# A change to a kernel

A Trainium2 kernel in raw Bass. Each change is traced through the code before it is run; then its result is given, and at the end why.

## The inputs

From the reference program:

~~~python
kernel_name = 'mk_gnn_ffn_d4_gnn_r16_c83fb4'
~~~

The reference program's inputs, by name, type and shape:

~~~text
x: float32 [3125, 256]
src: int32 [50000]
dst: int32 [50000]
edge_attr_256: float32 [50000, 256]
L0_gnn_W: float32 [256, 256]
L0_gnn_b: float32 [256]
L0_ffn_Wr: float32 [256, 8]
L0_ffn_W1s: float32 [256, 1024]
L0_ffn_b1s: float32 [1024]
L0_ffn_W2s: float32 [1024, 256]
L0_ffn_b2s: float32 [256]
L0_ffn_W1p: float32 [8, 256, 1024]
L0_ffn_b1p: float32 [8, 1024]
L0_ffn_W2p: float32 [8, 1024, 256]
L0_ffn_b2p: float32 [8, 256]
L1_gnn_W1: float32 [256, 512]
L1_gnn_b1: float32 [512]
L1_gnn_bn_gamma: float32 [512]
L1_gnn_bn_beta: float32 [512]
L1_gnn_W2: float32 [512, 256]
L1_gnn_b2: float32 [256]
L1_gnn_ln_w: float32 [256]
L1_gnn_ln_b: float32 [256]
L1_gnn_gn_w: float32 [256]
L1_gnn_gn_b: float32 [256]
L1_gnn_gn_ms: float32 [256]
L1_ffn_router_w: float32 [32, 256]
L1_ffn_router_b: float32 [32]
L1_ffn_W1: float32 [32, 256, 64]
L1_ffn_b1: float32 [32, 64]
L1_ffn_W2: float32 [32, 64, 256]
L1_ffn_b2: float32 [32, 256]
L2_gnn_W_s: float32 [256, 256]
L2_gnn_W_t: float32 [256, 256]
L2_gnn_W_attn: float32 [1, 256]
L2_gnn_W_fc: float32 [256, 256]
L2_gnn_b_fc: float32 [256]
L2_ffn_gate_w: float32 [256, 16]
L2_ffn_gate_b: float32 [16]
L2_ffn_w1: float32 [16, 256, 512]
L2_ffn_b1: float32 [16, 512]
L2_ffn_w2: float32 [16, 512, 256]
L2_ffn_b2: float32 [16, 256]
L2_ffn_gamma: float32 [256]
L2_ffn_beta: float32 [256]
L3_gnn_W: float32 [256, 256]
L3_gnn_attn_l: float32 [4, 64]
L3_gnn_attn_r: float32 [4, 64]
L3_ffn_W_fx: float32 [256, 512]
L3_ffn_b_fx: float32 [512]
L3_ffn_W_x: float32 [256, 512]
L3_ffn_b_x: float32 [512]
L3_ffn_W_slice: float32 [64, 64]
L3_ffn_b_slice: float32 [64]
L3_ffn_W_q: float32 [64, 64]
L3_ffn_W_k: float32 [64, 64]
L3_ffn_W_v: float32 [64, 64]
L3_ffn_W_out: float32 [512, 256]
L3_ffn_b_out: float32 [256]
L3_ffn_temperature: float32 [1, 8, 1, 1]
~~~

## The kernel

This version passes the check below. Parts that the changes do not touch are left out, as marked.

~~~python
from contextlib import ExitStack
import numpy as np
import concourse.bass as bass
import concourse.mybir as mybir
F32 = mybir.dt.float32
# ... lines 6 to 11 stand in the diff
ENG = mybir.EngineType
N = 3125
D = 256
T = 25
PT = 125
NE = 50000
EC = 400
NTE = 415
NP = 80
EP = 416
BIG = 1.0e30
EPS = 1e-5
class Mark:
# ... lines 25 to 27 left out
    def n(self, count):
        assert 0 < count <= self.total, (count, self.total)
        return self.sem, self.base + count * self.step
# ... lines 31 to 34 left out
    def up(self):
        self.raised += 1
        assert self.raised <= self.total, self.total
        return self.sem, self.step
# ... lines 39 to 41 left out
    def up(self, k):
        return self.marks[k % len(self.marks)].up
    def n(self, k):
        return self.marks[k % len(self.marks)].n(k // len(self.marks) + 1)
# ... lines 46 to 49 left out
    def up(self):
        self.count += 1
        return self.sem, 1
# ... lines 53 to 55 left out
class Kit:
    def __init__(self, nc, ctx, a, out):
# ... lines 58 to 62 left out
        self.bank = [ctx.enter_context(nc.psum_tensor(f"bank{i}", [128, 512], F32)) for i in range(8)]
        self.met = self.semaphore("met")
        self.own_v = Own(self.semaphore("own_v"))
        self.own_a = Own(self.semaphore("own_a"))
        self.n_meet = {"v": 0, "a": 0, "p": 0, "g": 0, "s": 0}
        self.loads = [[self.semaphore(f"load{i}"), 0] for i in range(12)]
# ... lines 69 to 71 left out
        self.ident = self.cst[:, 0:128]
        self.tri = self.cst[:, 128:256]
        self.ones = self.cst[:, 256:384]
        self.iota = self.cst[:, 384:512]
        self.iotaT = self.cst[:, 512:512 + EP]
        self.tokf = sb("tokf", [PT, T])
# ... lines 78 to 96 left out
        self.wb = sb("wb", [128, D])
        self.w_size, self.g_size = 32768, 6144
        self.big = sb("big", [128, self.w_size])
        self.small = sb("small", [128, self.g_size])
# ... lines 101 to 103 left out
        self.tabA = self.dram("tabA", [N, D])
# ... lines 105 to 108 left out
        self.ytabs = [self.dram(f"ytab{i}", [n * 128, D]) for i, n in enumerate((56, 56, 64))]
# ... lines 110 to 113 left out
    def semaphore(self, name):
# ... lines 115 to 122 left out
    def g(self, cols, dt=F32):
        o = self.g_at
        self.g_at += cols
        assert self.g_at <= self.g_size, self.g_at
        x = self.small[:, o:o + cols]
        return x if dt is F32 else x.bitcast(dt)
    def mark(self, total, step=1, keep=False, kind="sig"):
        spare = self.spare[kind]
        phys = spare.pop(0) if spare and not keep else [self.semaphore(kind), 0]
        m = Mark(phys[0], phys[1], total, step)
        phys[1] += total * step
        if not keep:
            self.open.append((kind, phys))
        self.every.append(m)
        return m
    def dma(self, total=1, keep=False, kind="dma"):
        return self.mark(total, 16, keep, kind)
    def ring(self, slots, total, kind="dma", keep=False):
        return Ring([self.dma((total - r + slots - 1) // slots, keep, kind) for r in range(min(slots, total))])
# ... lines 142 to 145 left out
    def ticket(self):
        at = self.loads[self.n_loads % len(self.loads)]
# ... lines 148 to 157 left out
    def xt(self, t):
        return self.X[:, t * D:(t + 1) * D]
    def values(self, etype, ap, hi):
        _, vals = self.nc.values_load_multi_w_load_instructions(
            ap, engines=(etype,), min_val=0, max_val=hi,
            skip_runtime_bounds_check_because="tile numbers are sums of comparisons, bounded by the shapes")
        return list(vals)
def load(s, ticket, dst, src):
    sem, value = ticket
    if value > 16:
        s.wait_ge(sem, value - 16)
    s.dma_start(dst, src).then_inc(sem, 16)
def row_index(ix, k):
    return bass.IndirectOffsetOnAxis(ap=ix[:, k:k + 1], axis=0)
class Offsets:
    def __init__(self, K, etype, table, hi, length=EP):
        self.K, self.etype, self.table, self.hi, self.length = K, etype, table, hi, length
    def at(self, k):
# ... lines 176 to 178 left out
def ln_tile(K, v, t, src, last=None):
# ... lines 180 to 183 left out
    def __init__(self, K, fresh=False):
        self.K = K
        self.var, self.root = (K.mark(1) if fresh else None), K.mark(1)
    def scalar(self, a):
        K = self.K
# ... lines 189 to 193 left out
        K = self.K
# ... lines 195 to 197 left out
def ln_apply(K, v, t, o, src=None):
    return v.tensor_scalar(o, K.xt(t) if src is None else src, K.mv[0:PT, 2 * t:2 * t + 1], K.rs[0:PT, t:t + 1],
                           ALU.subtract, ALU.mult)
class Group:
    def __init__(self, K, n, C, TP, wt, al, slot, row):
        self.K, self.n, self.C, self.TP, self.wt, self.slot, self.row = K, n, C, TP, wt, slot, row
# ... lines 204 to 207 left out
        self.acc, self.tmp, self.pf, self.kf = (al(C) for _ in range(4))
        self.ki, self.pi = al(C, I32), al(C, I32)
        self.totals, self.sums, self.rows = K.mark(1), K.mark(1), K.mark(1)
    def vector(self, v, val):
        K, n, C, TP, own = self.K, self.n, self.C, self.TP, self.K.own_v
        oh, sc, tot, pre, nt, tbe, off, cnt, ci = self.oh, self.sc, self.tot, self.pre, self.nt, self.tbe, self.off, self.cnt, self.ci
        acc, tmp, pf, kf, ki, pi, wt = self.acc, self.tmp, self.pf, self.kf, self.ki, self.pi, self.wt
# ... lines 215 to 287 left out
        K, n, b = self.K, self.n, self.K.bank[7]
# ... lines 289 to 291 left out
class Sort:
    def __init__(self, K):
        self.K = K
# ... lines 295 to 305 left out
        self.keyf, self.othf, self.winf, self.locf, self.tmpf = (W(EC) for _ in range(5))
# ... lines 307 to 313 left out
        self.at = K.w_at, K.g_at
        self.seg_at = K.w_at
        self.groups = []
        for o, (wt, row) in enumerate(((K.wtD, self.rowD[0:PT, :]), (K.wtS, K.rowS[:, :]))):
# ... lines 318 to 326 left out
        K, a = self.K, self.K.a
# ... lines 328 to 338 left out
    def vector(self, v):
        K, own = self.K, self.K.own_v
# ... lines 341 to 344 left out
        kf, of, wf, lf, tf = (q[0:PT, :] for q in (self.keyf, self.othf, self.winf, self.locf, self.tmpf))
# ... lines 346 to 349 left out
        for o, (key, oth, wt, wi) in enumerate(((self.dI, self.sI, K.wtD, K.wiD), (self.sI, self.dI, K.wtS, K.wiS))):
# ... lines 351 to 375 left out
            if o == 0:
                pf, kk = self.groups[0].pf[0:PT, :], self.groups[0].kf[0:PT, :]
# ... lines 378 to 380 left out
                for c in range(EC):
# ... lines 382 to 386 left out
                    if c % 4 == 0 and e < NP:
# ... lines 388 to 390 left out
                        for b, val in enumerate((self.packf, self.eidf)):
                            ins = v.tensor_scalar(self.pl[e % 3][b][0:PT, :], K.iota[0:PT, :], pf[:, e:e + 1], val[0:PT, e:e + 1],
# ... lines 393 to 396 left out
    def tensor(self, p):
        K = self.K
        self.groups[0].tensor(p)
        seg = K.big[0:PT, self.seg_at:self.seg_at + T * EC // 2].bitcast(BF16).rearrange("p (i c) -> p i c", c=EC)
        for c in range(EC):
# ... lines 402 to 404 left out
            if c % 4 == 0 and e < NP:
                p.wait_ge(*self.place.n(e + 1))
                for b in range(2):
                    ins = p.matmul(K.bank[b][:, 0:EP], self.pl[e % 3][b][0:PT, :], self.ptile[e % 3][0:PT, :], start=(e == 0), stop=(e == NP - 1))
                ins.then_inc(*self.placed.up)
        self.groups[1].tensor(p)
    def scalar(self, a):
        K = self.K
        a.wait_ge(*self.placed.all)
        for b in range(2):
            ins = a.activation(self.perm[b], K.bank[b][:, 0:EP], ACT.Copy)
# ... lines 416 to 420 left out
        K = self.K
# ... lines 422 to 431 left out
        self.K, self.sort = K, sort
# ... lines 433 to 435 left out
        K = self.K
# ... lines 437 to 449 left out
        self.K = K
# ... lines 451 to 455 left out
        K = self.K
# ... lines 457 to 462 left out
        K = self.K
# ... lines 464 to 468 left out
    def __init__(self, K, n_stores, fresh=False):
        self.K = K
        self.stats = LnStats(K, fresh)
        self.xn = [K.g(D) for _ in range(2)]
        self.xT = [K.g(2 * 128) for _ in range(2)]
        self.normed, self.flipped, self.turned = K.mark(T), K.mark(T), K.mark(T)
# ... lines 475 to 479 left out
    def transpose(self, p, t):
        K = self.K
        p.wait_ge(*self.normed.n(t + 1))
        if t >= 2:
            p.wait_ge(*self.turned.n(t - 1))
        p.transpose(K.bank[t % 2][:, 0:PT], self.xn[t % 2][0:PT, 0:128], K.ident[0:PT, 0:PT])
        p.transpose(K.bank[t % 2][:, 128:128 + PT], self.xn[t % 2][0:PT, 128:256], K.ident[0:PT, 0:PT]).then_inc(*self.flipped.up)
# ... lines 487 to 501 left out
class L0Project(Project):
    def __init__(self, K, sort):
        self.sort = sort
        K.w_at, K.g_at = sort.at
# ... lines 506 to 508 left out
        super().__init__(K, T, fresh=True)
# ... lines 510 to 512 left out
        self.lo, self.pk = K.W(EP, I32), K.W(EP, I32)
    def sync(self, s):
        K, a = self.K, self.K.a
# ... lines 516 to 524 left out
        K, own = self.K, self.K.own_v
# ... lines 526 to 551 left out
    def tensor(self, p):
        p.wait_ge(*self.sort.copied.all)
        p.wait_ge(*self.t_w)
        for i in range(T + 1):
            if i >= 1:
                t = i - 1
                p.wait_ge(*self.turned.n(t + 1))
# ... lines 559 to 568 left out
class EdgeSum:
    RG, RO, LAG = 8, 4, 3
    def __init__(self, K, acc, edge_rows=None):
        self.K, self.acc, self.edge_rows = K, acc, edge_rows
# ... lines 573 to 575 left out
        self.oneh, self.summed, self.added = K.mark(NTE), K.mark(NTE), K.mark(NTE)
# ... lines 577 to 580 left out
    def gpsimd(self, g):
        K = self.K
        for k in range(NTE):
            if k >= self.RG:
                g.wait_ge(*self.summed.n(k - self.RG + 1))
            g.indirect_dma_start(out=self.gb[k % self.RG], out_offset=None, in_=K.tabA, in_offset=row_index(K.idxD, k)).then_inc(*self.got.up(k))
# ... lines 587 to 593 left out
    def vector(self, v):
        K, acc = self.K, self.acc
        at = Offsets(K, ENG.DVE, K.wiD, 24 * 256)
        for i in range(1, NTE + self.LAG):
            if i <= NTE:
# ... lines 599 to 601 left out
                v.tensor_scalar(self.oh[k % self.RO][:, 0:PT], K.iota[:, 0:PT], K.locD[:, k:k + 1], None, ALU.is_equal).then_inc(*self.oneh.up)
# ... lines 603 to 607 left out
            if i >= self.LAG:
# ... lines 609 to 611 left out
                if k:
                    v.wait_ge(*self.added.n(k))
                v.tensor_tensor(rows, rows, K.bank[k % 4][0:PT, 0:D], ALU.add).then_inc(*self.added.up)
        v.wait_ge(*self.added.all)
# ... lines 616 to 621 left out
    def tensor(self, p):
        for k in range(NTE):
# ... lines 624 to 628 left out
            if k >= 4:
                p.wait_ge(*self.added.n(k - 3))
            p.matmul(self.K.bank[k % 4][0:PT, 0:D], self.oh[k % self.RO][:, 0:PT], self.gb[k % self.RG], start=True, stop=True).then_inc(*self.summed.up)
class L0Out:
    def __init__(self, K, acc, t_b):
        self.K, self.acc, self.t_b = K, acc, t_b
    def vector(self, v):
        K, own = self.K, self.K.own_v
        v.wait_ge(*self.t_b)
        for t in range(T):
            at = self.acc[0:PT, t * D:(t + 1) * D]
            v.scalar_tensor_tensor(out=at, in0=at, scalar=K.dis[0:PT, t:t + 1], in1=K.wb[0:PT, :], op0=ALU.mult, op1=ALU.add).then_inc(*own.up)
            v.wait_ge(*own.all)
            v.scalar_tensor_tensor(out=K.xt(t), in0=at, scalar=0.0, in1=K.xt(t), op0=ALU.max, op1=ALU.add).then_inc(*own.up)
            v.wait_ge(*own.all)
            ln_tile(K, v, t, K.xt(t))
class Moe:
    def __init__(self, K, layer, E, top, F, NT, key, router, rbias, ecols, shared=False, post=None, side=None):
        self.K, self.layer, self.E, self.top, self.F, self.NT, self.ecols, self.shared = K, layer, E, top, F, NT, ecols, shared
        self.key, self.router, self.rbias, self.post, self.side = key, router, rbias, post, side
        g = K.g
        self.hc, self.nch, self.w2off, self.C = min(128, F), (F + 127) // 128, 2 * F, T * top
        C = self.C
        K.w_at, K.g_at = E * ecols, 0
        self.Ew = E - 1 if shared else E
        self.step = max(1, 4096 // ecols)
        self.n_w = (self.Ew + self.step - 1) // self.step
        self.every = max(1, (T - 1) // self.n_w)
        self.rw, self.rb, self.b1, self.b2 = g(2 * E), g(E), g(E * self.nch), g(D)
        self.t_rw, self.t_rb, self.t_b1, self.t_b2 = K.ticket(), K.ticket(), K.ticket(), K.ticket()
        if shared:
            self.ws = K.big[:, (E - 1) * ecols:E * ecols]
            self.b1s = g(8)
            self.t_ws, self.t_b1s, self.t_wb = K.ticket(), K.ticket(), K.ticket()
        self.weights = K.dma(self.n_w + shared, keep=True)
        self.ch, self.wA, self.wB = g(C), g(T), g(T)
        self.wt = g(64)
        self.wi1, self.wi2, self.tix = g(64, I32), g(64, I32), g(64, I32)
        self.si, self.ri = g(C, I32), g(C, I32)
        self.m8, self.i8 = g(T * 8), g(T * 8, U32)
        kept = K.w_at, K.g_at
        self.stats = LnStats(K)
# ... lines 671 to 702 stand in the diff
        self.y_out = K.ring(2, NT)
        K.close()
        K.w_at, K.g_at = (0 if top == 2 else kept[0]), kept[1]
        self.RY = 4 * top
        self.yr = [g(D) for _ in range(self.RY)]
        self.mk, self.mk2 = [g(max(E, 8)) for _ in range(2)], [g(max(E, 8)) for _ in range(2)]
        self.mkT, self.tmp = [g(128) for _ in range(2)], [g(D) for _ in range(2)]
        self.y_in = K.ring(8, C, "gather")
        self.c_mask, self.c_flip, self.c_turn, self.c_bias = (K.mark(T) for _ in range(4))
        self.c_row = K.mark(C)
        if layer == 2:
            self.ycol = K.W(T * D)
        K.close()
    def scores_sync(self, s):
# ... lines 717 to 728 stand in the diff
            i = t // self.every
            if t % self.every == min(1, self.every - 1) and i < self.n_w:
                lo, hi = i * self.step * self.ecols, min((i + 1) * self.step, self.Ew) * self.ecols
                s.dma_start(K.big[:, lo:hi], a[self.key + "w"][:, lo:hi]).then_inc(*self.weights.up)
            if self.side:
                self.side.sync(s, 0)
        if self.shared:
            s.wait_ge(*self.out2.all)
            lo, hi = (E - 1) * self.ecols, E * self.ecols
            s.dma_start(K.big[:, lo:hi], a[self.key + "w"][:, lo:hi]).then_inc(*self.weights.up)
        for t in range(T - 3, T):
            s.wait_ge(*self.x_out.n(t))
    def scores_gpsimd(self, g):
        if self.side:
            for t in range(T):
                self.side.gpsimd(g, 0)
# ... lines 745 to 790 stand in the diff
                            p.wait_ge(*self.gelu[hf].n(t))
                        for j in range(4):
                            f = 4 * hf + j
                            for c in range(2):
# ... lines 795 to 816 stand in the diff
        if self.shared:
# ... lines 818 to 838 stand in the diff
        i83 = self.i8[0:PT, :].rearrange("p (t c) -> p t c", c=8)
        wA, wB, tmpf = self.wA[0:PT, :], self.wB[0:PT, :], self.tmpf
# ... lines 841 to 846 stand in the diff
            v.reciprocal(wA, wA).then_inc(*own.up)
# ... lines 848 to 869 stand in the diff
            a.activation(self.wB[0:PT, :], self.wA[0:PT, :], ACT.Exp).then_inc(*self.ratio.up)
    def group_tensor(self, p):
# ... lines 872 to 892 stand in the diff
                s.wait_ge(*self.e_yc.n(k + 1))
                s.dma_start(K.ytabs[self.layer][k * 128:(k + 1) * 128, :], self.ysb[k % 2]).then_inc(*self.y_out.up(k))
        s.wait_ge(*self.y_out.n(self.NT - 2))
        s.wait_ge(*self.y_out.n(self.NT - 1))
    def expert_vector(self, v):
        K, NT, nh, hc, nch = self.K, self.NT, self.nh, self.hc, self.nch
        late = 4 if nch == 1 else 3
        at = Offsets(K, ENG.DVE, self.wi2, (self.E - 1) * nch, 64)
        v.wait_ge(*self.t_b1)
        for i in range(2, NT + late):
            if nch == 1 and i >= late:
                self.expert_result(v, i - late)
            if i < NT + 2:
                k = i - 2
                off = at.at(k)
                if k >= 2:
                    v.wait_ge(*self.e_act[nh - 1].n(k - 1))
                v.tensor_copy(self.bsel[k % 2][0:hc, 0:nch], self.b1[0:hc, bass.ds(off, nch)]).then_inc(*self.e_bias.up)
                for hf in range(nh):
                    if k >= 2:
                        v.wait_ge(*self.e_hT[hf].n(k - 1))
                    v.wait_ge(*self.e_hid[hf].n(k + 1))
                    v.tensor_copy(self.hb[nh * (k % 2) + hf][:, 0:self.fw], K.bank[2 + hf][:, 0:self.fw]).then_inc(*self.e_copy[hf].up)
            if nch > 1 and i >= late:
# ... lines 917 to 920 left out
        v.wait_ge(*self.e_y.n(k + 1))
        v.tensor_copy(self.ysb[k % 2], self.K.bank[6 + k % 2][:, 0:D]).then_inc(*self.e_yc.up)
    def expert_tensor(self, p):
        K, NT, nh, nch = self.K, self.NT, self.nh, self.nch
        late = 4 if nch == 1 else 3
        at = Offsets(K, ENG.PE, self.wi1, (self.E - 1) * self.ecols, 64)
        where = [None] * NT
        p.wait_ge(*self.weights.all)
        for i in range(NT + late):
            if nch == 1 and i >= late:
                self.expert_second(p, i - late, where)
            if 1 <= i <= NT:
                k = i - 1
# ... lines 934 to 941 stand in the diff
                    nb = min(4, nch)
                    if k:
                        p.wait_ge(*self.e_act[hf].n(k))
                    p.wait_ge(*self.e_copy[hf].n(k + 1))
                    for j in range(nb):
                        m = p.transpose(K.bank[4 + hf][0:self.hc, j * 128:j * 128 + 128], self.hb[nh * (k % 2) + hf][:, j * self.hc:(j + 1) * self.hc], K.ident)
                    m.then_inc(*self.e_hT[hf].up)
            if 2 <= i < NT + 2:
                k = i - 2
                where[k] = at.at(k)
                p.wait_ge(*self.e_turn.n(k + 1))
                for hf in range(nh):
                    if k:
                        p.wait_ge(*self.e_copy[hf].n(k))
                    for c in range(2):
                        m = p.matmul(K.bank[2 + hf][:, 0:self.fw], pair(self.xgT[k % 2], 128)[:, c, :],
                                     K.big[:, bass.ds(where[k] + (c * self.F + hf * 512), self.fw)], start=(c == 0), stop=(c == 1))
                    m.then_inc(*self.e_hid[hf].up)
            if nch > 1 and i >= late:
                self.expert_second(p, i - late, where)
    def expert_second(self, p, k, where):
        K, hc, nch = self.K, self.hc, self.nch
# ... lines 964 to 971 left out
    def expert_scalar(self, a):
        K, NT, nh, nch = self.K, self.NT, self.nh, self.nch
        for i in range(1, NT + 3):
            if i <= NT:
                k = i - 1
                a.wait_ge(*self.e_flip.n(k + 1))
                if k >= 2:
                    a.wait_ge(*self.e_hid[nh - 1].n(k - 1))
                a.activation(pair(self.xgT[k % 2], 128), pair(K.bank[k % 2], 128), ACT.Copy).then_inc(*self.e_turn.up)
            if i >= 3:
                k = i - 3
                a.wait_ge(*self.e_bias.n(k + 1))
                if k >= self.RH:
                    a.wait_ge(*self.e_y.n(k - self.RH + 1))
                for hf in range(nh):
                    a.wait_ge(*self.e_hT[hf].n(k + 1))
                    for j in range(min(4, nch)):
                        f = 4 * hf + j
                        ins = a.activation(self.hT[k % self.RH][0:self.hc, f * 128:(f + 1) * 128], K.bank[4 + hf][0:self.hc, j * 128:j * 128 + 128],
                                           ACT.Gelu if self.layer == 0 else ACT.Relu, bias=self.bsel[k % 2][0:self.hc, f:f + 1])
                    ins.then_inc(*self.e_act[hf].up)
    def combine_gpsimd(self, g):
        K = self.K
# ... lines 995 to 1002 stand in the diff
            if i >= 2:
                t = i - 2
                tp = self.tmp[t % 2][0:PT, :]
                bias = K.bank[2 + t % 2][0:PT, 0:D]
                v.wait_ge(*self.c_bias.n(t + 1))
                v.wait_ge(*self.y_in.n(top * t))
                if top == 2:
                    v.scalar_tensor_tensor(out=tp, in0=self.yr[(2 * t) % self.RY][0:PT, :], scalar=self.wA[0:PT, t:t + 1], in1=bias,
                                           op0=ALU.mult, op1=ALU.add).then_inc(*self.c_row.up)
                    v.wait_ge(*self.c_row.n(2 * t + 1))
                    v.wait_ge(*self.y_in.n(2 * t + 1))
                    v.scalar_tensor_tensor(out=tp, in0=self.yr[(2 * t + 1) % self.RY][0:PT, :], scalar=self.wB[0:PT, t:t + 1], in1=tp,
                                           op0=ALU.mult, op1=ALU.add).then_inc(*self.c_row.up)
                else:
                    v.tensor_tensor(tp, self.yr[t % self.RY][0:PT, :], bias, ALU.add).then_inc(*self.c_row.up)
                v.wait_ge(*self.c_row.n(top * (t + 1)))
                self.post(K, v, self, t, tp)
            if i < T:
# ... lines 1021 to 1023 left out
                if top == 2:
                    v.tensor_scalar(m, K.iota[0:PT, 0:E], self.ch[0:PT, 2 * i:2 * i + 1], self.wA[0:PT, i:i + 1], ALU.is_equal, ALU.mult)
                    v.tensor_scalar(m2, K.iota[0:PT, 0:E], self.ch[0:PT, 2 * i + 1:2 * i + 2], self.wB[0:PT, i:i + 1],
                                    ALU.is_equal, ALU.mult).then_inc(*own.up)
                    v.wait_ge(*own.all)
                    v.tensor_tensor(m, m, m2, ALU.add).then_inc(*self.c_mask.up)
                else:
                    v.tensor_scalar(m, K.iota[0:PT, 0:E], self.ch[0:PT, i:i + 1], None, ALU.is_equal).then_inc(*self.c_mask.up)
        v.wait_ge(*own.all)
    def combine_tensor(self, p):
        K, E = self.K, self.E
        p.wait_ge(*self.t_b2)
        for i in range(T + 1):
            if i >= 1:
                t = i - 1
                p.wait_ge(*self.c_turn.n(t + 1))
                if t >= 2:
                    p.wait_ge(*self.c_row.n(self.top * (t - 1)))
                p.matmul(K.bank[2 + t % 2][0:PT, 0:D], self.mkT[t % 2][0:E, 0:PT], self.b2[0:E, :], start=True, stop=True).then_inc(*self.c_bias.up)
            if i < T:
# ... lines 1044 to 1046 left out
                p.transpose(K.bank[i % 2][0:E, 0:PT], self.mk[i % 2][0:PT, 0:E], K.ident[0:PT, 0:PT]).then_inc(*self.c_flip.up)
    def combine_scalar(self, a):
        K, E = self.K, self.E
        for t in range(T):
# ... lines 1051 to 1053 left out
            a.activation(self.mkT[t % 2][0:E, 0:PT], K.bank[t % 2][0:E, 0:PT], ACT.Copy).then_inc(*self.c_turn.up)
# ... lines 1055 to 1096 left out
def post_add(K, v, moe, t, tp):
    v.tensor_tensor(K.xt(t), K.xt(t), tp, ALU.add).then_inc(*K.own_v.up)
    v.wait_ge(*K.own_v.all)
    ln_tile(K, v, t, K.xt(t))
def post_relu(K, v, moe, t, tp):
    v.scalar_tensor_tensor(out=K.xt(t), in0=tp, scalar=0.0, in1=K.xt(t), op0=ALU.max, op1=ALU.add).then_inc(*K.own_v.up)
    v.wait_ge(*K.own_v.all)
    ln_tile(K, v, t, K.xt(t))
def post_norm(K, v, moe, t, tp):
    o = moe.ycol[0:PT, t * D:(t + 1) * D]
    ln_apply(K, v, t, o).then_inc(*K.own_v.up)
    v.wait_ge(*K.own_v.all)
    v.tensor_tensor(o, o, tp, ALU.add).then_inc(*K.own_v.up)
    v.wait_ge(*K.own_v.all)
# ... lines 1111 to 1121 left out
class L1Table:
    def __init__(self, K, edges):
        self.K, self.edges = K, edges
        K.w_at = K.g_at = 0
        self.acc, self.h1, self.h2 = K.W(T * D), K.W(4 * N), K.W(2 * N)
        self.stats = LnStats(K)
        self.normed, self.tab = K.mark(1), K.dma()
    def vector(self, v):
        self.stats.vector(v)
        for t in range(T):
            ins = ln_apply(self.K, v, t, self.acc[0:PT, t * D:(t + 1) * D])
# ... lines 1133 to 1144 left out
class L1Mlp:
    CHUNKS = [(i * 500, min(500, N - i * 500)) for i in range(7)]
    def __init__(self, K, tab, source):
        self.K, self.tab, self.source = K, tab, source
        g = K.g
        K.g_at = 0
        self.w1, self.w2, self.vec = g(1024), g(1024), g(24)
        self.t_w1, self.t_w2, self.t_vec = K.ticket(), K.ticket(), K.ticket()
        self.xT = [g(256) for _ in range(2)]
# ... lines 1154 to 1160 left out
        self.flipped, self.turned, self.hid, self.biased = (K.mark(T) for _ in range(4))
# ... lines 1162 to 1174 left out
        K, acc = self.K, self.tab.acc
# ... lines 1176 to 1210 left out
    def scalar(self, a):
        K = self.K
        a.wait_ge(*self.t_vec)
        for t in range(T):
# ... lines 1215 to 1219 left out
            for f in range(4):
                ins = a.activation(self.h1v[:, f, t * PT:(t + 1) * PT], K.bank[2 + t % 2][:, f * 128:f * 128 + PT], ACT.Identity, bias=self.vec[:, f:f + 1])
# ... lines 1222 to 1226 left out
        for c0, cn in self.CHUNKS:
            for f in range(4):
                ins = a.activation(self.h1v[:, f, c0:c0 + cn], self.h1v[:, f, c0:c0 + cn], ACT.Relu, scale=self.b4[:, f:f + 1], bias=self.b4[:, 4 + f:5 + f])
# ... lines 1230 to 1234 left out
        for o in range(2):
            ins = a.activation(self.h2v[:, o, :], self.h2v[:, o, :], ACT.Relu, scale=self.q[2][:, o:o + 1], bias=self.q[3][:, o:o + 1])
        ins.then_inc(*self.final.up)
    def vector(self, v):
        K, own = self.K, self.K.own_v
# ... lines 1240 to 1245 left out
        for f in range(4):
            ins = v.bn_aggr(bmv[:, 2 * f:2 * f + 2], bst[:, f * T * 6:(f + 1) * T * 6])
# ... lines 1248 to 1323 left out
DP = 386
# ... lines 1325 to 1328 left out
        K.w_at = K.g_at = 0
        self.ps, self.pt, self.acc = W(T * DP, BF16), W(T * DP, BF16), W(T * D)
        self.wi2 = [W(EP, I32), W(EP, I32)]
# ... lines 1332 to 1334 left out
        self.raw, self.lo = W(EP, I32), W(EP, I32)
# ... lines 1336 to 1350 left out
        K, a = self.K, self.K.a
# ... lines 1352 to 1360 left out
        K, own = self.K, self.K.own_v
# ... lines 1362 to 1436 left out
class L2Max:
    def __init__(self, K, proj):
        self.K, self.pr = K, proj
        g = K.g
        K.w_at, K.g_at = proj.w_end, 0
# ... lines 1442 to 1452 left out
        K = self.K
# ... lines 1454 to 1458 left out
        K, pr = self.K, self.pr
# ... lines 1460 to 1489 left out
        K, pr = self.K, self.pr
# ... lines 1491 to 1510 left out
    def tensor(self, p):
        K, pr = self.K, self.pr
        at = Offsets(K, ENG.PE, pr.wi2[0], 24 * 2 * DP)
# ... lines 1514 to 1539 left out
        self.K, self.pr = K, proj
        g = K.g
        K.w_at, K.g_at = proj.w_end, 0
# ... lines 1543 to 1550 left out
        K, pr, own = self.K, self.pr, self.K.own_v
# ... lines 1552 to 1602 left out
class L2Sum:
    RB = 7
    def __init__(self, K, proj):
        self.K, self.pr = K, proj
        g = K.g
        K.w_at, K.g_at = proj.w_end, 0
# ... lines 1609 to 1618 left out
        K = self.K
# ... lines 1620 to 1623 left out
    def vector(self, v):
        K, pr = self.K, self.pr
        at = Offsets(K, ENG.DVE, K.wiD, 24 * D)
# ... lines 1627 to 1659 left out
        K = self.K
# ... lines 1661 to 1676 left out
    def tensor(self, p):
        K, pr = self.K, self.pr
        at = Offsets(K, ENG.PE, pr.wi2[1], 24 * 2 * DP)
# ... lines 1680 to 1702 left out
        self.K, self.pr = K, proj
        K.w_at, K.g_at = proj.w_end, 0
        self.mf = K.g(2 * D)
        self.xT = [K.g(256) for _ in range(2)]
        self.t_f, self.t_b = K.ticket(), K.ticket()
        self.flipped, self.turned, self.product, self.out = (K.mark(T) for _ in range(4))
# ... lines 1709 to 1713 left out
        K, own = self.K, self.K.own_v
# ... lines 1715 to 1724 left out
        K, acc = self.K, self.pr.acc
# ... lines 1726 to 1745 left out
        self.K, self.moe = K, moe
# ... lines 1747 to 1755 left out
        K, own = self.K, self.K.own_v
# ... lines 1757 to 1771 left out
AW = D + 4
# ... lines 1773 to 1776 left out
        K.w_at = K.g_at = 0
# ... lines 1778 to 1795 left out
        K, a = self.K, self.K.a
# ... lines 1797 to 1806 left out
        K, own = self.K, self.K.own_v
# ... lines 1808 to 1824 left out
        K = self.K
# ... lines 1826 to 1836 left out
        K = self.K
# ... lines 1838 to 1854 left out
class L3Max:
    def __init__(self, K, proj):
        self.K, self.pr = K, proj
        g = K.g
        K.w_at, K.g_at = proj.w_end, 0
# ... lines 1860 to 1862 left out
        self.oneh, self.spread, self.field, self.top, self.kept = (K.mark(NTE) for _ in range(5))
    def gpsimd(self, g):
        K = self.K
# ... lines 1866 to 1869 left out
    def vector(self, v):
        K, pr = self.K, self.pr
        at = Offsets(K, ENG.DVE, pr.wi4, 24 * 4)
# ... lines 1873 to 1892 left out
    def scalar(self, a):
        K, pr = self.K, self.pr
        for k in range(NTE):
# ... lines 1896 to 1898 left out
            for h in range(4):
                ins = a.activation(self.dg[k % 4][:, h * 128:(h + 1) * 128], K.ident, ACT.Copy, scale=pr.A1[:, 4 * k + h:4 * k + h + 1])
            ins.then_inc(*self.spread.up)
    def tensor(self, p):
        K, pr = self.K, self.pr
# ... lines 1904 to 1913 left out
        self.K, self.pr = K, proj
        K.w_at, K.g_at = proj.w_end, 0
        self.t1 = K.g(T * 4)
    def vector(self, v):
        pr, own = self.pr, self.K.own_v
# ... lines 1919 to 1932 left out
class L3Sum:
    GB, RO, RG = 8, 18, 8
    def __init__(self, K, proj):
        self.K, self.pr = K, proj
        g = K.g
        K.w_at, K.g_at = proj.w_end, 0
# ... lines 1939 to 1945 left out
        (self.oneh, self.flipped, self.turned, self.picked, self.joined, self.weighted, self.summed, self.added) = (K.mark(NTE) for _ in range(8))
        self.taken, self.score, self.expo = (K.mark(self.n_g) for _ in range(3))
    def gpsimd(self, g):
        K = self.K
# ... lines 1950 to 1953 left out
    def vector(self, v):
        K, pr, own, GB = self.K, self.pr, self.K.own_v, self.GB
        at = Offsets(K, ENG.DVE, pr.wiA, 24 * AW)
# ... lines 1957 to 2001 left out
        K, pr, GB = self.K, self.pr, self.GB
# ... lines 2003 to 2019 left out
    def tensor(self, p):
        K, pr, GB = self.K, self.pr, self.GB
        at = Offsets(K, ENG.PE, pr.wi8, 24 * 24)
# ... lines 2023 to 2046 left out
        self.K, self.pr = K, proj
# ... lines 2048 to 2574 left out
def layouts(i):
# ... lines 2576 to 2583 left out
    def experts(w1, w2):
        E_, F_ = w1.shape[0], w1.shape[2]
# ... lines 2586 to 2591 left out
    def b1(b):
        E_, F_ = b.shape
# ... lines 2594 to 2640 left out
~~~

## The check

Each version is built for the chip and then run in the instruction-level simulator with its race detector on. The run must end, and the outputs must be finite and agree with the reference within bounds. A version can fail by a data race, a semaphore race, a deadlock, NaN or inf, wrong values, a read of memory that it has not written, or a refusal by the build. The simulator fills memory that was never written with NaN and refuses most reads of bytes that still belong to an earlier tile.

## Change 1, to the kernel above

~~~diff
--- before.py
+++ after.py
@@ -6,6 +6,7 @@
 I32 = mybir.dt.int32
 U32 = mybir.dt.uint32
 BF16 = mybir.dt.bfloat16
+F16 = mybir.dt.float16
 ALU = mybir.AluOpType
 ACT = mybir.ActivationFunctionType
 AXX = mybir.AxisListType.X
@@ -671,32 +672,35 @@
         self.xn = [g(D) for _ in range(3)]
         self.xT = [g(256) for _ in range(2)]
         self.lg = g(T * E)
+        self.HALF = 13
         if shared:
             self.hsh = [g(8 * 128) for _ in range(2)]
             self.ysh = g(D)
             self.hid, self.gelu = [K.mark(T), K.mark(T)], [K.mark(T), K.mark(T)]
             self.out2, self.added = K.mark(T), K.mark(T)
         self.normed, self.flipped, self.turned = K.mark(T), K.mark(T), K.mark(T)
-        self.logits, self.taken = K.mark(T), K.mark(T)
+        self.logits = K.mark(T)
         self.x_out = K.ring(3, T)
         K.close()
         K.g_at = kept[1]
         self.group = Group(K, E, C, 64, self.wt, g, self.si[0:PT, :], self.ri[0:PT, :])
-        self.tmpf = g(64)
-        self.ohp, self.ohk = [g(128) for _ in range(3)], [g(64) for _ in range(3)]
+        self.tmpf, self.tixt = g(64), g(64)
+        self.iota16 = g(64, F16)
+        self.ohp, self.ohk = [g(64, F16) for _ in range(4)], [g(64, F16) for _ in range(4)]
         self.placed, self.token = K.mark(C), K.mark(C)
         if top == 2:
             self.gap, self.ratio = K.mark(1), K.mark(1)
         K.close()
         K.g_at = kept[1]
         self.nh, self.fw = (F + 511) // 512, min(F, 512)
-        self.xg, self.xgT = [g(D) for _ in range(3)], [g(256) for _ in range(2)]
+        self.RX = 3
+        self.xg, self.xgT = [g(D) for _ in range(self.RX)], [g(256) for _ in range(2)]
         self.hb = [g(self.fw) for _ in range(2 * self.nh)]
         self.RH = 2 if self.nch == 1 else 1
         self.hT = [g(self.nch * 128) for _ in range(self.RH)]
         self.bsel = [g(8) for _ in range(2)]
         self.ysb = [g(D) for _ in range(2)]
-        self.rows_in = K.ring(3, NT, "gather")
+        self.rows_in = K.ring(self.RX, NT, "gather")
         self.e_flip, self.e_turn, self.e_bias = K.mark(NT), K.mark(NT), K.mark(NT)
         self.e_hid, self.e_copy, self.e_hT, self.e_act = ([K.mark(NT) for _ in range(self.nh)] for _ in range(4))
         self.e_y, self.e_yc = K.mark(NT), K.mark(NT)
@@ -717,12 +721,12 @@
         K, a, E = self.K, self.K.a, self.E
         load(s, self.t_rw, self.rw, a[self.router])
         load(s, self.t_rb, self.rb[0:PT, :], a[self.rbias])
-        load(s, self.t_b1, self.b1[0:self.hc, :], a[self.key + "b1"])
-        load(s, self.t_b2, self.b2[0:E, :], a[self.key + "b2"])
         if self.shared:
             load(s, self.t_ws, self.ws, a["L0_ws"])
             load(s, self.t_b1s, self.b1s, a["L0_b1s"])
             load(s, self.t_wb, K.wb[:, :], a["L0_b2s"])
+        load(s, self.t_b1, self.b1[0:self.hc, :], a[self.key + "b1"])
+        load(s, self.t_b2, self.b2[0:E, :], a[self.key + "b2"])
         for t in range(T):
             s.wait_ge(*self.normed.n(t + 1))
             s.dma_start(K.tabA[t * PT:(t + 1) * PT, :], self.xn[t % 3][0:PT, :]).then_inc(*self.x_out.up(t))
@@ -745,46 +749,58 @@
     def scores_vector(self, v):
         K, E = self.K, self.E
         self.stats.vector(v)
-        v.wait_ge(*self.t_rb)
         if self.shared:
             v.wait_ge(*self.t_wb)
         for i in range(T + 3):
-            if i >= 3 and self.shared:
-                t = i - 3
-                v.wait_ge(*self.out2.n(t + 1))
-                v.tensor_tensor(self.ysh[0:PT, :], K.bank[5][0:PT, 0:D], K.wb[0:PT, :], ALU.add).then_inc(*self.added.up)
-                v.wait_ge(*self.added.n(t + 1))
-                v.tensor_tensor(K.xt(t), K.xt(t), self.ysh[0:PT, :], ALU.add).then_inc(*K.own_v.up)
-            if 2 <= i < T + 2:
-                t = i - 2
-                lt, m8 = self.lg[0:PT, t * E:(t + 1) * E], self.m8[0:PT, 8 * t:8 * t + 8]
-                v.wait_ge(*self.logits.n(t + 1))
-                v.tensor_tensor(lt, K.bank[6 + t % 2][0:PT, 0:E], self.rb[0:PT, :], ALU.add).then_inc(*self.taken.up)
-                v.wait_ge(*self.taken.n(t + 1))
-                v.max(out=m8, in_=lt).then_inc(*K.own_v.up)
-                v.wait_ge(*K.own_v.all)
-                v.max_index(out=self.i8[0:PT, 8 * t:8 * t + 8], in_max=m8, in_values=lt).then_inc(*K.own_v.up)
             if i < T:
                 if i >= 3:
                     v.wait_ge(*self.flipped.n(i - 2))
                     v.wait_ge(*self.x_out.n(i - 3))
                 ln_apply(K, v, i, self.xn[i % 3][0:PT, :]).then_inc(*self.normed.up)
-        v.wait_ge(*K.own_v.all)
+            if i >= 3 and self.shared:
+                t = i - 3
+                v.wait_ge(*K.own_v.all)
+                v.wait_ge(*self.out2.n(t + 1))
+                v.tensor_tensor(self.ysh[0:PT, :], K.bank[5][0:PT, 0:D], K.wb[0:PT, :], ALU.add).then_inc(*self.added.up)
+                v.wait_ge(*self.added.n(t + 1))
+                v.tensor_tensor(K.xt(t), K.xt(t), self.ysh[0:PT, :], ALU.add).then_inc(*K.own_v.up)
+            if i == self.HALF + 3:
+                self.choose(v, 0, self.HALF)
+        self.choose(v, self.HALF, T)
+    def choose(self, v, lo, hi):
+        K, E, own = self.K, self.E, self.K.own_v
+        n = hi - lo
+        lg = self.lg[0:PT, lo * E:hi * E].rearrange("p (t e) -> p t e", e=E)
+        if lo == 0:
+            v.wait_ge(*self.t_rb)
+        v.wait_ge(*self.logits.n(hi))
+        v.tensor_tensor(lg, K.bank[6 + (lo > 0)][0:PT, 0:n * E].rearrange("p (t e) -> p t e", e=E),
+                        self.rb[0:PT, :].unsqueeze(1).broadcast_to([PT, n, E]), ALU.add).then_inc(*own.up)
+        v.wait_ge(*own.all)
+        for t in range(lo, hi):
+            v.max(out=self.m8[0:PT, 8 * t:8 * t + 8], in_=self.lg[0:PT, t * E:(t + 1) * E]).then_inc(*own.up)
+        v.wait_ge(*own.all)
+        for t in range(lo, hi):
+            v.max_index(out=self.i8[0:PT, 8 * t:8 * t + 8], in_max=self.m8[0:PT, 8 * t:8 * t + 8],
+                        in_values=self.lg[0:PT, t * E:(t + 1) * E]).then_inc(*own.up)
+        v.wait_ge(*own.all)
+    def scores_flip(self, p, t):
+        K = self.K
+        p.wait_ge(*self.normed.n(t + 1))
+        if t >= 2:
+            p.wait_ge(*self.turned.n(t - 1))
+        p.transpose(K.bank[t % 2][:, 0:PT], self.xn[t % 3][0:PT, 0:128], K.ident[0:PT, 0:PT])
+        p.transpose(K.bank[t % 2][:, 128:128 + PT], self.xn[t % 3][0:PT, 128:256], K.ident[0:PT, 0:PT]).then_inc(*self.flipped.up)
     def scores_tensor(self, p):
         K, E, F = self.K, self.E, self.F
+        self.scores_flip(p, 0)
         p.wait_ge(*self.t_rw)
         if self.shared:
             p.wait_ge(*self.t_ws)
-        for i in range(T + 2):
-            if 1 <= i <= T:
-                t = i - 1
+        for t in range(T + 1):
+            if t < T:
                 xT = pair(self.xT[t % 2], PT)
                 p.wait_ge(*self.turned.n(t + 1))
-                if t >= 2:
-                    p.wait_ge(*self.taken.n(t - 1))
-                for c in range(2):
-                    m = p.matmul(K.bank[6 + t % 2][0:PT, 0:E], xT[:, c, :], self.rw[:, c * E:(c + 1) * E], start=(c == 0), stop=(c == 1))
-                m.then_inc(*self.logits.up)
                 if self.shared:
                     for hf in range(2):
                         if t:
@@ -795,22 +811,22 @@
                                 m = p.matmul(K.bank[3 + hf][:, j * 128:j * 128 + PT], self.ws[:, c * F + f * 128:c * F + f * 128 + 128],
                                              xT[:, c, :], start=(c == 0), stop=(c == 1))
                         m.then_inc(*self.hid[hf].up)
-            if i >= 2 and self.shared:
-                t = i - 2
-                p.wait_ge(*self.gelu[0].n(t + 1))
-                p.wait_ge(*self.gelu[1].n(t + 1))
-                if t:
-                    p.wait_ge(*self.added.n(t))
+                at = t % self.HALF * E
+                for c in range(2):
+                    m = p.matmul(K.bank[6 + t // self.HALF][0:PT, at:at + E], xT[:, c, :], self.rw[:, c * E:(c + 1) * E], start=(c == 0), stop=(c == 1))
+                m.then_inc(*self.logits.up)
+            if t + 1 < T:
+                self.scores_flip(p, t + 1)
+            if t >= 1 and self.shared:
+                u = t - 1
+                p.wait_ge(*self.gelu[0].n(u + 1))
+                p.wait_ge(*self.gelu[1].n(u + 1))
+                if u:
+                    p.wait_ge(*self.added.n(u))
                 for f in range(8):
-                    m = p.matmul(K.bank[5][0:PT, 0:D], self.hsh[t % 2][:, f * 128:f * 128 + PT], self.ws[:, self.w2off + f * D:self.w2off + (f + 1) * D],
+                    m = p.matmul(K.bank[5][0:PT, 0:D], self.hsh[u % 2][:, f * 128:f * 128 + PT], self.ws[:, self.w2off + f * D:self.w2off + (f + 1) * D],
                                  start=(f == 0), stop=(f == 7))
                 m.then_inc(*self.out2.up)
-            if i < T:
-                p.wait_ge(*self.normed.n(i + 1))
-                if i >= 2:
-                    p.wait_ge(*self.turned.n(i - 1))
-                p.transpose(K.bank[i % 2][:, 0:PT], self.xn[i % 3][0:PT, 0:128], K.ident[0:PT, 0:PT])
-                p.transpose(K.bank[i % 2][:, 128:128 + PT], self.xn[i % 3][0:PT, 128:256], K.ident[0:PT, 0:PT]).then_inc(*self.flipped.up)
     def scores_scalar(self, a):
         K = self.K
         self.stats.scalar(a)
@@ -818,21 +834,22 @@
             a.wait_ge(*self.t_b1s)
         for i in range(T + 1):
             if i >= 1 and self.shared:
-                t = i - 1
-                for hf in range(2):
-                    a.wait_ge(*self.hid[hf].n(t + 1))
-                    if t >= 2 and hf == 0:
-                        a.wait_ge(*self.out2.n(t - 1))
-                    for j in range(4):
-                        f = 4 * hf + j
-                        ins = a.activation(self.hsh[t % 2][:, f * 128:f * 128 + PT], K.bank[3 + hf][:, j * 128:j * 128 + PT], ACT.Gelu,
-                                           bias=self.b1s[:, f:f + 1])
-                    ins.then_inc(*self.gelu[hf].up)
+                self.scores_gelu(a, i - 1, 0)
             if i < T:
                 a.wait_ge(*self.flipped.n(i + 1))
                 if i >= 2:
-                    a.wait_ge(*(self.hid[1] if self.shared else self.logits).n(i - 1))
+                    a.wait_ge(*self.logits.n(i - 1))
                 a.activation(pair(self.xT[i % 2], PT), pair(K.bank[i % 2], PT), ACT.Copy).then_inc(*self.turned.up)
+            if i >= 1 and self.shared:
+                self.scores_gelu(a, i - 1, 1)
+    def scores_gelu(self, a, t, hf):
+        a.wait_ge(*self.hid[hf].n(t + 1))
+        if t >= 2 and hf == 0:
+            a.wait_ge(*self.out2.n(t - 1))
+        for j in range(4):
+            f = 4 * hf + j
+            ins = a.activation(self.hsh[t % 2][:, f * 128:f * 128 + PT], self.K.bank[3 + hf][:, j * 128:j * 128 + PT], ACT.Gelu, bias=self.b1s[:, f:f + 1])
+        ins.then_inc(*self.gelu[hf].up)
     def group_vector(self, v):
         K, own, top, E = self.K, self.K.own_v, self.top, self.E
         m83 = self.m8[0:PT, :].rearrange("p (t c) -> p t c", c=8)
@@ -841,6 +858,9 @@
         v.tensor_copy(self.ch[0:PT, :].rearrange("p (t k) -> p t k", k=top), i83[:, :, 0:top]).then_inc(*own.up)
         if top == 2:
             v.tensor_tensor(wA, m83[:, :, 1], m83[:, :, 0], ALU.subtract).then_inc(*self.gap.up)
+        v.tensor_copy(self.iota16, K.iota).then_inc(*own.up)
+        v.memset(self.si, 0).then_inc(*own.up)
+        if top == 2:
             v.wait_ge(*self.ratio.n(1))
             v.tensor_scalar(wA, wB, 1.0, None, ALU.add).then_inc(*own.up)
             v.wait_ge(*own.all)
@@ -848,22 +868,26 @@
             v.wait_ge(*own.all)
             v.tensor_tensor(wB, wB, wA, ALU.mult).then_inc(*own.up)
         self.group.vector(v, self.ch[0:PT, :])
-        v.tensor_scalar(tmpf, self.wt, float(self.ecols), None, ALU.mult).then_inc(*own.up)
-        v.wait_ge(*own.all)
-        v.tensor_copy(self.wi1, tmpf).then_inc(*own.up)
-        v.wait_ge(*own.all)
-        v.tensor_scalar(tmpf, self.wt, float(self.nch), None, ALU.mult).then_inc(*own.up)
-        v.wait_ge(*own.all)
-        v.tensor_copy(self.wi2, tmpf)
         pf, kf = self.group.pf, self.group.kf
         for c in range(self.C):
-            if c >= 3:
-                v.wait_ge(*self.token.n(c - 2))
-            v.tensor_scalar(self.ohp[c % 3][0:PT, :], K.iota[0:PT, :], pf[0:PT, c:c + 1], None, ALU.is_equal)
-            v.tensor_scalar(self.ohk[c % 3][0:PT, :], K.iotaT[0:PT, 0:64], kf[0:PT, c:c + 1], K.tokf[:, c // top:c // top + 1],
+            ohk = self.ohk[c % 4]
+            if c >= 4:
+                v.wait_ge(*self.token.n(c - 3))
+            v.tensor_scalar(self.ohp[c % 4][0:PT, :], self.iota16[0:PT, :], pf[0:PT, c:c + 1], None, ALU.is_equal)
+            v.tensor_scalar(ohk[0:PT, 0:64], self.iota16[0:PT, 0:64], kf[0:PT, c:c + 1], float(c // top), ALU.is_equal, ALU.mult)
+            v.tensor_scalar(ohk[0:PT, 64:128], self.iota16[0:PT, 0:64], kf[0:PT, c:c + 1], K.tokf[:, 0:1],
                             ALU.is_equal, ALU.mult).then_inc(*self.placed.up)
+        v.tensor_scalar(tmpf, self.wt, float(self.ecols), None, ALU.mult).then_inc(*own.up)
+        v.wait_ge(*own.all)
+        v.tensor_copy(self.wi1, tmpf).then_inc(*own.up)
+        v.wait_ge(*own.all)
+        v.tensor_scalar(tmpf, self.wt, float(self.nch), None, ALU.mult).then_inc(*own.up)
+        v.wait_ge(*own.all)
+        v.tensor_copy(self.wi2, tmpf)
         v.wait_ge(*self.token.all)
-        v.tensor_copy(self.tix, K.bank[3][:, 0:64])
+        v.tensor_copy(self.tixt, K.bank[3][:, 0:64]).then_inc(*own.up)
+        v.wait_ge(*own.all)
+        v.scalar_tensor_tensor(out=self.tix, in0=self.tixt, scalar=125.0, in1=K.bank[3][:, 64:128], op0=ALU.mult, op1=ALU.add)
     def group_scalar(self, a):
         if self.top == 2:
             a.wait_ge(*self.gap.n(1))
@@ -872,21 +896,21 @@
         self.group.tensor(p)
         for c in range(self.C):
             p.wait_ge(*self.placed.n(c + 1))
-            p.matmul(self.K.bank[3][:, 0:64], self.ohp[c % 3][0:PT, :], self.ohk[c % 3][0:PT, :], start=(c == 0),
+            p.matmul(self.K.bank[3][:, 0:128], self.ohp[c % 4][0:PT, :], self.ohk[c % 4][0:PT, :], start=(c == 0),
                      stop=(c == self.C - 1)).then_inc(*self.token.up)
     def expert_gpsimd(self, g):
         K = self.K
         for k in range(self.NT):
-            if self.side:
+            if k >= self.RX:
+                g.wait_ge(*self.e_flip.n(k - self.RX + 1))
+            g.indirect_dma_start(out=self.xg[k % self.RX], out_offset=None, in_=K.tabA, in_offset=row_index(self.tix, k)).then_inc(*self.rows_in.up(k))
+            if self.side and k >= 2:
                 self.side.gpsimd(g, 1)
-            if k >= 3:
-                g.wait_ge(*self.e_flip.n(k - 2))
-            g.indirect_dma_start(out=self.xg[k % 3], out_offset=None, in_=K.tabA, in_offset=row_index(self.tix, k)).then_inc(*self.rows_in.up(k))
     def expert_sync(self, s):
         K = self.K
         late = 4 if self.nch == 1 else 3
         for i in range(self.NT + late):
-            if self.side and i < self.NT:
+            if self.side and 2 <= i < self.NT:
                 self.side.sync(s, 1)
             if i >= late:
                 k = i - late
@@ -934,8 +958,8 @@
                 p.wait_ge(*self.rows_in.n(k))
                 if k >= 2:
                     p.wait_ge(*self.e_turn.n(k - 1))
-                p.transpose(K.bank[k % 2][:, 0:128], self.xg[k % 3][:, 0:128], K.ident)
-                p.transpose(K.bank[k % 2][:, 128:256], self.xg[k % 3][:, 128:256], K.ident).then_inc(*self.e_flip.up)
+                p.transpose(K.bank[k % 2][:, 0:128], self.xg[k % self.RX][:, 0:128], K.ident)
+                p.transpose(K.bank[k % 2][:, 128:256], self.xg[k % self.RX][:, 128:256], K.ident).then_inc(*self.e_flip.up)
             if 3 <= i < NT + 3:
                 k = i - 3
                 for hf in range(nh):
@@ -995,8 +1019,8 @@
         for c in range(self.C):
             if c >= self.RY:
                 g.wait_ge(*self.c_row.n(c - self.RY + 1))
-            g.indirect_dma_start(out=self.yr[c % self.RY][0:PT, :], out_offset=None, in_=K.ytabs[self.layer],
-                                 in_offset=bass.IndirectOffsetOnAxis(ap=self.si[0:PT, c:c + 1], axis=0)).then_inc(*self.y_in.up(c))
+            g.indirect_dma_start(out=self.yr[c % self.RY], out_offset=None, in_=K.ytabs[self.layer],
+                                 in_offset=row_index(self.si, c)).then_inc(*self.y_in.up(c))
     def combine_vector(self, v):
         K, own, E, top = self.K, self.K.own_v, self.E, self.top
         for i in range(T + 2):
~~~

### Trace

1. The hunks, in order.
 - Adds `F16`.
 - `Moe.__init__`: adds `HALF = 13`, drops mark `taken`, adds `tixt` and `iota16`, makes `ohp`/`ohk` four fp16 slots each, names `RX = 3`.
 - `scores_sync`: the `b1` and `b2` loads move last.
 - `scores_vector`: `ln_apply` comes first in each trip; logits are gathered by `choose` in two halves from banks 6 and 7.
 - `scores_tensor`: transposes move to `scores_flip`, and logits land at `t % HALF * E`.
 - `scores_scalar`: GELU is split around the copy to `xT`.
 - `group_vector`/`group_tensor`: fp16 one-hots, `si` cleared, token index built from two halves of bank 3, `wi1`/`wi2` moved later.
 - Expert and combine: side work starts at trip 2; the combine gather covers 128 partitions.

2. Logits placement. With T=25, t=0..12 writes bank 6 and t=13..24 writes bank 7, at columns 0..12E and 0..11E. Does `start=(c == 0)` for t=1 destroy t=0's logits? By the Trainium skill's PSUM page it clears bits over the bank and quadrants, not data. The c=0 and c=1 pair of one t is adjacent on PE, with no other group of that bank between them. Each t therefore sums correctly and earlier columns stay.

3. Bank conflict in `choose`. The first call, at i=16, does `v.wait_ge(*self.logits.n(hi))` with hi=13, so t=0..12 are complete; PE's t=13 goes to bank 7 while VectorE reads bank 6. The second call waits for 25 and nothing later writes bank 7 in this stage. That removes any need for `taken`.

4. Operands of `choose`. `lg`, the bank slice and the broadcast `rb` are all [125, n, E], with only one PSUM input. `own.all` waits separate the add, the `max` calls and the `max_index` calls. The `t_rb` wait now stands in the lo=0 call, before `rb`'s first read.

5. PE against ScalarE, first trips. PE: flip(0), weight waits, then t=0 waits `turned.n(1)`. ScalarE i=0: `flipped.n(1)`, copy, turned=1. PE t=0: hidden halves, logits=1, then flip(1), needing `normed.n(2)`. ScalarE i=1: GELU(0,0) on `hid[0].n(1)`, then `flipped.n(2)`, turned=2, then GELU(0,1). PE t=1: `turned.n(2)`, hidden half 0 after `gelu[0].n(1)`, half 1 after `gelu[1].n(1)`, logits=2, flip(2) after `turned.n(1)`, and out2 for u=0. No cycle appears.

6. Middle trip, i=10 on ScalarE. GELU(9,0) needs `hid[0].n(10)` from PE t=9 and `out2.n(8)` from PE t=8. That out2 has u=7 and needs `gelu[1].n(8)`, raised at ScalarE i=8. Then `flipped.n(11)` comes from flip(10) in PE t=9, which needs `turned.n(9)`, already raised. At the end, PE t=25 does only u=24, after GELU(24,1) at ScalarE i=25. The chain drains.

7. `xT` reuse. The old shared wait was `hid[1]`; now logits follow the hidden matmuls. The wait is `logits.n(i - 1)`, the last reader of `xT` for t=i-2, and the TensorE page states that MATMULs complete in program order. This covers both uses.

8. VectorE against PE. VectorE at i waits `out2.n(i - 2)`, produced in PE trip t=i-2 after flip(i-1), which needs `normed.n(i)`. VectorE has already issued i+1 normalisations in that trip. At i=16, `choose` needs logits 13, from PE t=12, needing normed 13 of 17. The last trip, i=27, needs out2=25, which PE t=25 gives. The residual add into `xt(i-3)` follows `ln_apply` of that tile, and `own.all` stands before `ysh` is rewritten.

9. Loads. Distinct tickets are only reordered; every consumer keeps its own wait.

10. fp16 exactness. `iota16` is 64 fp32 columns viewed as 128 fp16, matching `K.iota`. Values are at most 127; `float(c // top)` is at most 24; `tokf` column 0 should hold rows 0..124, consistent with the `tabA` store at `t * PT`. All are exact in fp16, products are summed in fp32 PSUM, and 125·t+p reproduces the token. Empty slots give 0. The replaced `K.iotaT[0:64]` is assumed to count 0..63; the constant's contents are left out.

11. One-hot ring. At c=4, slot 0 is rewritten after `token.n(1)`; at C-1 the wait is `token.n(C-4)`, which is matmul C-5, the same slot. `placed` is raised by the third write of a trip. Matmul shapes are [125,128] by [125,128] into 128 columns of bank 3, both operands fp16. The final read follows `token.all`, and `tixt` is waited on before the combining instruction, which has one PSUM input and an int32 output.

12. Does the loop read `pf`/`kf` too early? Two `own.all` waits that followed `group.vector` now come after the loop. The tail of `Group.vector` is left out; `wt` was already read directly after it with no wait, suggesting a waited ending, but for `pf` and `kf` this remains open. `iota16` and the `si` clear are issued before it; for top 2, printed `own.all` waits cover them, and otherwise the group must wait for `ch`.

13. Space. The group stage held 64+384+192=640 columns beside the Group; it now holds 128+64+256+256=704. Growth is 64 columns of 6144, with the total not formable.

14. Combine gather. `si` rows 125..127 are zeroed by `memset`, so those partitions fetch row 0, which the experts wrote. `yr` slots have 128 partitions, and readers take only `0:PT`.

15. Side work. Both queues now make NT-2 calls in the expert stage, matching each other. How the side object finishes its remainder is left out. The gather wait `e_flip.n(k - 2)` is unchanged in value.

16. Weighing. No printed line yields a failure. The riskiest new access is the bank 6 read during later logits, closed by `logits.n(hi)` and the bank split; the least visible is the early `pf`/`kf` read. The forecast is a pass.

Verdict before the run: it passes the check (chance of passing: 80 in 100).

### Result

The version passed the check. It also gave the right result on a Trainium2 chip.

## Why change 1 passed

A near version failed with a data race:

~~~text
RaceCondition: Single-core race (core 0)
WRITE(small) without proper synchronization with prior op READ(small) which is DVE instruction #1853, but this WRITE is only synchronized with DVE instructions through #1852.
Prior Instruction I-7294 : DVE TensorTensor wait:S[sig_27]>=81 out=[dt.float32@X_set:[[6400, 125], [1, 256]]] in=[dt.float32@X_set:[[6400, 125], [1, 256]], dt.float32@small_set+4736:[[6144, 125], [1, 256]]] op=AluOpType.add  update:S[own_v_2]++1
[cut]
~~~

From that version to this one:

~~~diff
--- before.py
+++ after.py
@@ -760,4 +760,5 @@
             if i >= 3 and self.shared:
                 t = i - 3
+                v.wait_ge(*K.own_v.all)
                 v.wait_ge(*self.out2.n(t + 1))
                 v.tensor_tensor(self.ysh[0:PT, :], K.bank[5][0:PT, 0:D], K.wb[0:PT, :], ALU.add).then_inc(*self.added.up)
~~~

The place most easily broken is `self.ysh`, one buffer with no ring. In each trip `scores_vector` writes it with `v.tensor_tensor(self.ysh[0:PT, :], K.bank[5]...)`, then reads it in `v.tensor_tensor(K.xt(t), K.xt(t), self.ysh[0:PT, :], ALU.add).then_inc(*K.own_v.up)`. The next trip's write must follow that read's completion. `added` does not give this: it is raised by the write, before the read.

The line that orders them is `v.wait_ge(*K.own_v.all)` at the head of the shared block. The near version differs by that line alone. Its message names the earlier read: a DVE TensorTensor that adds into `X` from `small` and raises `own_v`, hence the residual add. The later write into `small` was synchronised only through DVE #1852, while the read is #1853. The writer is not printed, but in `scores_vector` the next write to the bytes that this read takes from `small` is the next trip's `ysh` write, and the one added line stands directly before it.

Before the change the `max`/`max_index` block of each trip held `v.wait_ge(*K.own_v.all)` between the residual add and the next `ysh` write. Moving that block into `choose` took the wait away. The rule, from the message, is that issue order on the VectorE queue does not order a write after an earlier read there; a semaphore wait or an explicit drain must.

The trace in hindsight. Step 8 reached the deciding line: "`own.all` stands before `ysh` is rewritten". It closes the risk in half a sentence and does not say that the removed per-trip block had carried that wait.

Step 12 has a false count: "Two `own.all` waits that followed `group.vector` now come after the loop". The printed block holds three: after the `ecols` product, after the copy to `wi1`, and after the `nch` product.

Step 12 rested on the left-out tail of `Group.vector`, step 10 on unprinted constants, step 15 on the side object. The pass settles the early `pf`/`kf` read and these values for the simulator; the chip result was right as well.

To carry over. When per-tile work is moved out of a VectorE loop, list the waits inside it and check whether one also ordered the reuse of a single buffer such as `ysh`; a semaphore raised by the buffer's write does not cover its later read.
